# Attention start-up: when ring banks are first released, loading of the second quarter's keys and queries, order of early SP transfers, and the warm-up matmul count

A Trainium2 kernel in raw Bass, reviewed for correctness before it was run.

## The reference

~~~python
import numpy as np
import jax
import jax.numpy as jnp
def _softmax(x, axis=-1):
    return jax.nn.softmax(x, axis=axis)
def _gelu(x):
    return jax.nn.gelu(x, approximate=True)
def _silu(x):
    return jax.nn.silu(x)
def _sigmoid(x):
    return jax.nn.sigmoid(x)
def _layernorm(x, axis=-1, eps=1e-05):
    m = jnp.mean(x, axis=axis, keepdims=True)
    v = jnp.var(x, axis=axis, keepdims=True)
    return (x - m) / jnp.sqrt(v + eps)
def _scatter_add(tgt, idx, src, axis=0):
    return tgt.at[idx].add(src)
def _segment_sum(src, seg, n):
    return jax.ops.segment_sum(src, seg, n)
kernel_name = 'mk_xattn_ffn_d1_seqx_r4_e2babb'
def setup_inputs(seed: int=0):
    np.random.seed(seed)
    _w = jnp.asarray
    def _rec_inputs():
        import jax
        import jax.numpy as jnp
        _rk = jax.random.key(seed)
        x = -0.0002928 + 1 * jax.random.normal(jax.random.fold_in(_rk, 1), (8, 512, 256), jnp.float32)
        _lenS = 512 - jax.random.randint(jax.random.fold_in(_rk, 7), (8,), 0, max(1, 512 // 4) + 1, jnp.int32)
        _lenS2 = 1601 - jax.random.randint(jax.random.fold_in(_rk, 8), (8,), 0, max(1, 1601 // 4) + 1, jnp.int32)
        _ctx_1024P = jax.random.normal(jax.random.fold_in(_rk, 11), (8, 16, 256), jnp.float32)
        _ctx_1024c = jax.random.dirichlet(jax.random.fold_in(_rk, 511), 0.3 * jnp.ones((16,), jnp.float32), (8, 1601))
        _ctx_1024t = jnp.einsum('bsk,bkd->bsd', _ctx_1024c, _ctx_1024P)
        _ctx_1024t = _ctx_1024t * jax.lax.rsqrt(jnp.mean(jnp.square(_ctx_1024t)) + 1e-12) * 0.953939
        ctx_1024 = -1.39393e-06 + 0.999914 * (_ctx_1024t + 0.3 * jax.random.normal(jax.random.fold_in(_rk, 611), (8, 1601, 256), jnp.float32))
        return (x, ctx_1024)
    x, ctx_1024 = _rec_inputs()
    def _L0_xattn_setup():
        import jax, jax.numpy as jnp
        import numpy as np
        EMBED_DIM = 256
        NUM_HEADS = 16
        HEAD_DIM = EMBED_DIM // NUM_HEADS
        key = jax.random.key(seed)
        ks = jax.random.split(key, 7)
        B, S, E = (2, 512, EMBED_DIM)
        bound = float(np.sqrt(6.0 / (E + E)))
        mkw = lambda k: jax.random.uniform(k, (E, E), jnp.float32, -bound, bound)
        return {'query': jax.random.normal(ks[0], (B, S, E), jnp.float32), 'key': jax.random.normal(ks[1], (B, S, E), jnp.float32), 'value': jax.random.normal(ks[2], (B, S, E), jnp.float32), 'Wq': mkw(ks[3]), 'Wk': mkw(ks[4]), 'Wv': mkw(ks[5]), 'Wo': mkw(ks[6])}
    _L0_xattn_all = _L0_xattn_setup()
    _L0_xattn_in = {k: v for k, v in _L0_xattn_all.items() if k in ('Wq', 'Wk', 'Wv', 'Wo')}
    del _L0_xattn_all
    def _L0_ffn_setup():
        import jax, jax.numpy as jnp
        import numpy as np
        B, S, D = (4, 1024, 256)
        E, F_EXP = (16, 512)
        F_C = 2.0
        F_SH = 512
        key = jax.random.key(seed)
        ks = jax.random.split(key, 8)
        s = 0.02
        return {'hidden_states': jax.random.normal(ks[0], (B, S, D), jnp.float32), 'gate_w': jax.random.normal(ks[1], (E, D), jnp.float32) * s, 'Wg': jax.random.normal(ks[2], (E, F_EXP, D), jnp.float32) * s, 'Wu': jax.random.normal(ks[3], (E, F_EXP, D), jnp.float32) * s, 'Wd': jax.random.normal(ks[4], (E, D, F_EXP), jnp.float32) * s, 'Ws_g': jax.random.normal(ks[5], (F_SH, D), jnp.float32) * s, 'Ws_u': jax.random.normal(ks[6], (F_SH, D), jnp.float32) * s, 'Ws_d': jax.random.normal(ks[7], (D, F_SH), jnp.float32) * s}
    _L0_ffn_all = _L0_ffn_setup()
    _L0_ffn_in = {k: v for k, v in _L0_ffn_all.items() if k in ('gate_w', 'Wg', 'Wu', 'Wd', 'Ws_g', 'Ws_u', 'Ws_d')}
    del _L0_ffn_all
    return {'x': x, 'ctx_1024': ctx_1024, 'L0_xattn_Wq': _L0_xattn_in['Wq'], 'L0_xattn_Wk': _L0_xattn_in['Wk'], 'L0_xattn_Wv': _L0_xattn_in['Wv'], 'L0_xattn_Wo': _L0_xattn_in['Wo'], 'L0_ffn_gate_w': _L0_ffn_in['gate_w'], 'L0_ffn_Wg': _L0_ffn_in['Wg'], 'L0_ffn_Wu': _L0_ffn_in['Wu'], 'L0_ffn_Wd': _L0_ffn_in['Wd'], 'L0_ffn_Ws_g': _L0_ffn_in['Ws_g'], 'L0_ffn_Ws_u': _L0_ffn_in['Ws_u'], 'L0_ffn_Ws_d': _L0_ffn_in['Ws_d']}
def reference(x, ctx_1024, L0_xattn_Wq, L0_xattn_Wk, L0_xattn_Wv, L0_xattn_Wo, L0_ffn_gate_w, L0_ffn_Wg, L0_ffn_Wu, L0_ffn_Wd, L0_ffn_Ws_g, L0_ffn_Ws_u, L0_ffn_Ws_d):
    import jax
    import jax.numpy as jnp
    def _L0_xattn_ref(query, key, value, Wq, Wk, Wv, Wo):
        import jax, jax.numpy as jnp
        import numpy as np
        EMBED_DIM = 256
        NUM_HEADS = 16
        HEAD_DIM = EMBED_DIM // NUM_HEADS
        B, L, E = query.shape
        H, D = (NUM_HEADS, HEAD_DIM)
        scale = D ** (-0.5)
        q = (query @ Wq.T).reshape(B, L, H, D) * scale
        k = (key @ Wk.T).reshape(B, -1, H, D)
        v = (value @ Wv.T).reshape(B, -1, H, D)
        scores = jax.nn.sigmoid(jnp.einsum('blhd,bshd->bhls', q, k))
        o = jnp.einsum('bhls,bshd->blhd', scores, v).reshape(B, L, E)
        return o @ Wo.T
    def _L0_ffn_ref(hidden_states, gate_w, Wg, Wu, Wd, Ws_g, Ws_u, Ws_d):
        import jax, jax.numpy as jnp
        import numpy as np
        B, S, D = (4, 1024, 256)
        E, F_EXP = (16, 512)
        F_C = 2.0
        F_SH = 512
        b, s, d = hidden_states.shape
        e = gate_w.shape[0]
        cap = int(s * F_C / e)
        logits = jnp.einsum('bsd,ed->bse', hidden_states, gate_w)
        scores = jax.nn.softmax(logits, axis=-1).transpose(0, 2, 1)
        topk_w, topk_idx = jax.lax.top_k(scores, cap)
        x_tok = jnp.take_along_axis(hidden_states[:, None, :, :], topk_idx[..., None], axis=2)
        g = jnp.einsum('becd,efd->becf', x_tok, Wg)
        u = jnp.einsum('becd,efd->becf', x_tok, Wu)
        h = jax.nn.gelu(g, approximate=False) * u
        eo = jnp.einsum('becf,edf->becd', h, Wd) * topk_w[..., None]
        offs = (jnp.arange(b) * s)[:, None, None]
        flat_idx = (topk_idx + offs).reshape(-1)
        flat = jnp.zeros((b * s, d), hidden_states.dtype)
        flat = flat.at[flat_idx].add(eo.reshape(-1, d))
        out = flat.reshape(b, s, d)
        gs = jnp.einsum('bsd,fd->bsf', hidden_states, Ws_g)
        us = jnp.einsum('bsd,fd->bsf', hidden_states, Ws_u)
        shared = jnp.einsum('bsf,df->bsd', jax.nn.gelu(gs, approximate=False) * us, Ws_d)
        return out + shared
    x = x + _L0_xattn_ref(_layernorm(x, axis=-1), ctx_1024, ctx_1024, L0_xattn_Wq, L0_xattn_Wk, L0_xattn_Wv, L0_xattn_Wo)
    x = x + _L0_ffn_ref(_layernorm(x, axis=-1), L0_ffn_gate_w, L0_ffn_Wg, L0_ffn_Wu, L0_ffn_Wd, L0_ffn_Ws_g, L0_ffn_Ws_u, L0_ffn_Ws_d)
    return x
_drawn_inputs = setup_inputs
def setup_inputs(seed=0):
    import zlib
    import numpy as np
    out = dict(_drawn_inputs(seed))
    spreads = {}
    factors = {'L0_ffn_gate_w': 35.734,
     'L0_ffn_Wg': 39.435,
     'L0_ffn_Wu': 32.223,
     'L0_ffn_Wd': 33.429,
     'L0_ffn_Ws_g': 21.642,
     'L0_ffn_Ws_u': 8.0,
     'L0_ffn_Ws_d': 8.0}
    for name, (base, spread) in spreads.items():
        noise = np.random.default_rng([zlib.crc32(name.encode()), seed]).standard_normal(out[name].shape)
        drawn = base * np.exp(spread * noise) if base else spread * noise
        out[name] = jnp.asarray(drawn.astype(out[name].dtype))
    for name, factor in factors.items():
        out[name] = (out[name] * factor).astype(out[name].dtype)
    return out
~~~

## The kernel before

This version passed the check below.

Parts that the change does not touch are left out, as marked.

~~~python
from contextlib import ExitStack
import concourse.bass as bass
from concourse import mybir
from concourse.alu_op_type import AluOpType as ALU
F32 = mybir.dt.float32
F32R = mybir.dt.float32r
I32 = mybir.dt.int32
U32 = mybir.dt.uint32
ACT = mybir.ActivationFunctionType
AX_X = mybir.AxisListType.X
P = 128
B, S, D = 8, 512, 256
T = 1601
TP = T + 1
H, HD = 16, 16
KC = D // P
TT = S // P
NST = -(-T // P)
CHUNK = 512
NCH = -(-TP // CHUNK)
SCALE = HD ** -0.5
QUARTERS = 4 * B
QPB = 4 * NST
QUADS = QPB * B
GROUPS = 2 * NST
RING = 5
KEY_RING = 3
KEY_PART = (0, 1, 0)
QUERY_PART = (0, 0, 1)
STACK = HD * len(KEY_PART)
ROWS = P // 2
STACK_DMAS = 16 * 2 * len(KEY_PART)
TURN = 32
BLOCKS = P // TURN
PLACE_DMAS = 16 * BLOCKS ** 2
DIRECT_ROWS = 2
E, F, CAP = 16, 512, 64
FT = F // P
SETS = E + 1
UNITS = B + E
EPS = 1e-5
WQ, WK, WV, WO = range(4)
def key_rows(st):
    return min(P, T - P * st)
def chunk_of(kc):
    s0 = CHUNK * kc
    return s0, min(CHUNK, TP - s0), range(s0 // P, min(NST, (s0 + CHUNK) // P))
def quad_of(n):
    quarter, st = divmod(n, NST)
    return quarter // 4, quarter // 2 % 2, quarter % 2, st
BEFORE = [("T", 0, 0), ("T", 0, 1), ("K", 0, 0, 0), ("Q", 0, 0), ("V", 0, 0, 0), ("V", 0, 0, 1),
          ("K", 0, 1, 0), ("K", 0, 0, 1), ("V", 0, 1, 0), ("V", 0, 1, 1), ("K", 0, 1, 1)]
FIRST = BEFORE[:4]
BANK_AFTER = {("V", 0, 1, 0): ("T", 0, 0), ("V", 0, 1, 1): ("T", 0, 1), ("K", 0, 1, 1): ("K", 0, 1, 0)}
BY_ACT = [task for task in BEFORE if task[0] != "V"]
# ... lines 56 to 75 left out
OPENING = ("SSTSSWSSTWSSTSWSSTSWSSTSWSSSWWSSWSTTSSSWWSSTSWSSTSWSSSWWWSSTSWSSSWWSTSTSSWSSWSTSTSSWWSSSWW"
           "STSTSSWWSSSWWSTSWSSSWWSTSWSSTSWSSTSWSSTSWSSTSWSSTSWSSSWWSTTSTSWSSSWWSSSWWSSTSWSSSWWSSSWWSS")
EACH = ("SSWWSSTSWSSSWWSTSTSSWWSSTSSWSSSWWSSTSSWSSSWWSSTSWSSSWWSTSTSSWWSSSWWSSSWWSSTSWSSTSWSSSWWSTS"
        "WSSSWWSSSWWSTSWSSTSWSSTSWSSSWTWSSTSWSSTSWSSTSWSSSWWSTTSSWSTSWSSSWWSSSWWSSTSWSSSWWSSSWWSS")
CLOSING = ("SSSWWSSSWWSSTSSWSSSWWSSTSSWSSWSSWSSWSSWSWSSWSSWSSWSSWSSWSSWSSWSWSSWSSWSSWSWSSWSSWSSWSWSSWS"
           "SWSSWTSSWSSWSSWSSWSWSSWSSWSSWSSWSSWSSWSSWSSWSSWSSWSSWSSWSSWSSWSSWSSWSSWW")
def steps():
    out, pair, tile = [], 0, 0
    for b in range(B):
        mine, products = [], iter(beside(b))
        for what in (OPENING if b == 0 else EACH if b + 1 < B else CLOSING):
            if what == "S":
                mine.append(("S", pair))
                pair += 1
            elif what == "W":
                mine.append(("W", tile))
                tile += 1
            else:
                mine.append(("T", next(products)))
        assert next(products, None) is None
        out.append(mine)
    assert pair == 2 * QUADS and tile == QUADS
    return out
STEPS = steps()
ORDER = BEFORE + [which for b in range(B) for what, which in STEPS[b] if what == "T"]
AFTER = [("O", B - 1, 0), ("O", B - 1, 1), ("N", B - 1, 0), ("N", B - 1, 1), ("G", B - 1)]
ORDER += AFTER
COUNT = {task: i + 1 for i, task in enumerate(ORDER)}
KEY_ORDER = [task for task in ORDER if task[0] == "K"]
DIRECT = [("K", 0, 0, kc) for kc in range(NCH)]
WRITTEN = [task for task in KEY_ORDER if task not in DIRECT]
SLOTS = 3
FIRST_SLOT = 1
IN_RING = [which for b in range(B) for _, which in
           [s for s in STEPS[b] if s[0] == "S" or (s[0] == "T" and s[1][0] != "G")]]
SLOT = {x: (i + FIRST_SLOT) % SLOTS for i, x in enumerate(IN_RING)}
LEFT = {x: IN_RING[i - SLOTS] if i >= SLOTS else BEFORE[-1] for i, x in enumerate(IN_RING)}
HALVED = [task for task in IN_RING if not isinstance(task, int) and task[0] in "KQ"]
LAST_OF = {(b, kc): [t for t in ORDER if (t[0] == "K" and t[1::2] == (b, kc)) or t[:3] == ("V", b, kc)][-1]
           for b in range(B) for kc in range(NCH)}
def keys_loaded(quarter):
    slot = quarter % KEY_RING
    return STACK_DMAS * sum(q % KEY_RING == slot for q in range(1, quarter + 1))
def parts_written(buf, i):
    return 16 * len(WRITTEN[:i][buf::2])
def split_of(i):
    return i + 1 if i < 2 else 2 * i
class Count:
    def __init__(self):
        self.n = 0
    def up(self):
        self.n += 1
        return 1
    def now(self):
        return self.n
def piece(n, i):
    if n + 1 < UNITS:
        return i, slice(0, S)
    return i % FT, slice(S // 2 * (i // FT), S // 2 * (i // FT + 1))
def wait_past(engine, sem, value):
    if value > 0:
        engine.wait_ge(sem, value)
def build(nc, x, ctx_t, w_attn, gate_t, w_gu, w_d, out):
    with ExitStack() as keep:
        def sem(name):
            return keep.enter_context(nc.semaphore(name))
        def dram(name, shape, dt):
            return nc.dram_tensor(name, shape, dt, kind="Internal").ap()
        def sbuf(stack):
            return lambda name, shape, dt=F32: stack.enter_context(nc.sbuf_tensor(name, shape, dt))
        key_scr = [[dram(f"key_scr{p}{g}", (2, P, TP), F32) for g in range(2)] for p in range(2)]
        query_scr = [[dram(f"query_scr{p}{g}", (2, P, S), F32) for g in range(2)] for p in range(2)]
        resid_scr = dram("resid_scr", (B, P, TT, D), F32)
# ... lines 149 to 193 left out
        with ExitStack() as stage_a:
            sa = sbuf(stage_a)
            ctx_raw = [sa(f"ctx_raw{i}", [P, KC, CHUNK]) for i in range(2)]
            ctx_hi = sa("ctx_hi", [P, KC, CHUNK], F32R)
            ctx_lo = sa("ctx_lo", [P, KC, CHUNK], F32R)
            key_parts = [sa(f"key_parts{i}", [P, 2, CHUNK], F32R) for i in range(2)]
            query_parts = [sa(f"query_parts{i}", [P, 2, S], F32R) for i in range(2)]
            values = [sa("values0", [P, NST, 2, 4, 2 * HD])]
            values.append(sa("values1", [P, NST, 2, 4, 2 * HD]))
            keys = [sa(f"keys{i}", [P, 2, TP + 2], F32R) for i in range(KEY_RING)]
            queries = [sa(f"queries{i}", [P, 2, 2, S], F32R) for i in range(2)]
            with ExitStack() as early_stage:
                ctx_next = [sbuf(early_stage)(f"ctx_next{i}", [P, KC, CHUNK], F32R) for i in range(2)]
            probs = sa("probs", [P, RING, 4, S])
            ctx_tail = [sa(f"ctx_tail{i}", [P, KC, TP - CHUNK * (NCH - 1)], F32R) for i in range(2)]
            gate_out = sa("gate_out", [P, P])
            whole = sa("whole", [P, S])
# ... lines 211 to 241 left out
        score = [keep.enter_context(nc.psum_tensor(f"score{i}", [P, 2, S], F32)) for i in range(3)]
        acc = keep.enter_context(nc.psum_tensor("acc", [P, S], F32))
        misc = keep.enter_context(nc.psum_tensor("misc", [P, S], F32))
        sums_bank = [acc, misc]
        first_bank = dict(zip(BEFORE, (score[0][:, 0, :], score[0][:, 1, :], score[1][:, 0, :], score[2][:, 0, :],
                                       score[1][:, 1, :], score[2][:, 1, :], misc[:], acc[:],
                                       score[0][:, 0, :], score[0][:, 1, :], misc[:])))
# ... lines 249 to 258 left out
        gate_in = sem("gate_in")
        w_split = sem("w_split")
        gates_in = sem("gates_in")
        w_first_hi = sem("w_first_hi")
        w_late_lo = sem("w_late_lo")
        ctx_first_hi = sem("ctx_first_hi")
        ln_first = sem("ln_first")
        first_hi = sem("first_hi")
        first_queries_in = sem("first_queries_in")
        first_copies_in = sem("first_copies_in")
        mask_step = sem("mask_step")
        ctx_in = [sem(f"ctx_in{i}") for i in range(2)]
        ctx_split = sem("ctx_split")
        x_in = sem("x_in")
        x_again_in = sem("x_again_in")
        ln_step = sem("ln_step")
        xn_ready = sem("xn_ready")
        norm_ready = sem("norm_ready")
        norm_turned = sem("norm_turned")
        norm_placed = sem("norm_placed")
        norm_split = sem("norm_split")
        split_step = sem("split_step")
        misc_full = sem("misc_full")
        misc_copied = sem("misc_copied")
        direct_written = sem("direct_written")
        key_written = [sem(f"key_written{i}") for i in range(2)]
        first_keys_in = [sem(f"first_keys_in{i}") for i in range(NCH)]
        keys_in = [sem(f"keys_in{i}") for i in range(KEY_RING)]
        query_written = [sem(f"query_written{i}") for i in range(2)]
        queries_in = [sem(f"queries_in{i}") for i in range(2)]
        scores_done = sem("scores_done")
        probs_done = sem("probs_done")
        quad_done = sem("quad_done")
        acc_copied = sem("acc_copied")
        halves_added = sem("halves_added")
        o_split = sem("o_split")
        post_stored = sem("post_stored")
        nt_stored = sem("nt_stored")
        set_in = [sem(f"set_in{i}") for i in range(2)]
        set_hi = sem("set_hi")
        set_split = sem("set_split")
        tok_in = [sem(f"tok_in{i}") for i in range(2)]
        resid_read = [sem(f"resid_read{i}") for i in range(2)]
        g_full = sem("g_full")
        u_full = sem("u_full")
        gelu_done = sem("gelu_done")
        hidden_done = sem("hidden_done")
        hid_hi_done = sem("hid_hi_done")
        hid_split = sem("hid_split")
        d_full = sem("d_full")
        d_copied = sem("d_copied")
        scaled = sem("scaled")
        tok_full = sem("tok_full")
        tok_copied = sem("tok_copied")
        turned = sem("turned")
# ... lines 314 to 323 left out
        SHARED_OUT = 16 * (B // 2)
        W2 = (w_hi, w_lo)
        PRODUCTS = ((0, 0), (0, 1), (1, 0))
        FIRST_PRODUCTS = ((0, 0), (1, 0), (0, 1))
        STORE = 32
# ... lines 329 to 331 left out
        def _(sp):
# ... lines 333 to 341 left out
            def write_keys(task):
# ... lines 343 to 346 left out
                if task in DIRECT:
                    sp.dma_start(to, direct_parts[kc][:, :, 0:n].bitcast(F32)).then_inc(direct_written, 16)
                    return
                buf = WRITTEN.index(task) % 2
                sp.dma_start(to, key_parts[buf][:, :, 0:n].bitcast(F32)).then_inc(key_written[buf], 16)
            def keys_written(task):
                if task in DIRECT:
                    sp.wait_ge(direct_written, 16 * len(DIRECT))
                    return
                done = WRITTEN.index(task) + 1
                for buf in range(2):
                    wait_past(sp, key_written[buf], parts_written(buf, done))
            def read_keys(quarter, s0, n, arrived):
                b, half, e, _ = quad_of(NST * quarter)
                for j, part in enumerate(KEY_PART):
                    for g in range(2):
                        sp.dma_start(
                            keys[quarter % KEY_RING][stack_rows(j, g), :, s0:s0 + n].bitcast(F32),
                            key_scr[b % 2][half][part, scratch_rows(e, g), s0:s0 + n]
                            .rearrange("(r h) s -> r h s", r=HD)).then_inc(arrived, 16)
            def stack_keys(quarter):
                b, half, _, _ = quad_of(NST * quarter)
                keys_written(("K", b, half, NCH - 1))
                wait_past(sp, scores_done, GROUPS * (quarter - KEY_RING + 1))
                read_keys(quarter, 0, TP, keys_in[quarter % KEY_RING])
            def write_queries(b, half):
                sp.wait_ge(misc_copied, COUNT["Q", b, half])
                sp.dma_start(query_scr[b % 2][half].rearrange("j p s -> p j s"),
                             query_parts[half][:].bitcast(F32)).then_inc(query_written[half], 16)
            def stack_queries(b, half):
                sp.wait_ge(query_written[half], 16 * (b + half))
                wait_past(sp, scores_done, GROUPS * (4 * (b - 1) + 2 * half + 2))
                for j, part in enumerate(QUERY_PART):
                    for g in range(2):
                        for e in range(2):
# ... lines 382 to 385 left out
            def load_resid_a(b):
                if b:
                    sp.wait_ge(post_stored, STORE * b)
                else:
                    sp.wait_ge(direct_written, 16 * len(DIRECT))
                    sp.wait_ge(first_keys_in[2], STACK_DMAS)
                sp.dma_start(resid[:], x_rows[b]).then_inc(x_again_in, 16)
            def load_x(b):
                sp.wait_ge(misc_copied, COUNT["T", b - 1, KC - 1])
                sp.dma_start(xn[:], x_rows[b]).then_inc(x_in, 16)
# ... lines 396 to 400 left out
            def store_norm_t(b):
                if b + 1 < B:
                    sp.wait_ge(norm_split, b + 1)
                else:
                    sp.wait_ge(misc_copied, COUNT["N", b, KC - 1])
                for part, tile in enumerate((nt_hi, nt_lo)):
                    sp.dma_start(norm_t_scr[part][b], tile[:].bitcast(F32)).then_inc(nt_stored, 16)
            def place_gates(b):
# ... lines 409 to 412 left out
                                 ).then_inc(gates_in, 16)
            def place_keys(kc, parts=(0, 1)):
                s0, n, _ = chunk_of(kc)
                for j, part in enumerate(KEY_PART):
                    for g in range(2 if part in parts else 0):
                        sp.dma_start(
                            keys[0][stack_rows(j, g), :, s0:s0 + n].bitcast(F32),
                            direct_parts[kc][scratch_rows(0, g), part, 0:n].bitcast(F32)
                            ).then_inc(first_keys_in[kc], 16)
            def first_keys(kc):
                task = ("K", 0, 0, kc)
                if task in BEFORE:
                    sp.wait_ge(first_hi, BY_ACT.index(task) + 1)
                    place_keys(kc, (0,))
                    sp.wait_ge(misc_copied, COUNT[task])
                    place_keys(kc, (1,))
                else:
                    sp.wait_ge(misc_copied, COUNT[task])
                    place_keys(kc)
            def second_queries():
                sp.wait_ge(misc_copied, COUNT["Q", 0, 0])
                for j, part in enumerate(QUERY_PART):
                    for g in range(2):
                        sp.dma_start(queries[0][stack_rows(j, g), 1, :, :].bitcast(F32),
                                     query_parts[0][scratch_rows(1, g), part, :].bitcast(F32)
                                     ).then_inc(queries_in[0], 16)
            first_keys(0)
            write_keys(("K", 0, 1, 0))
            first_keys(1)
            write_keys(("K", 0, 1, 1))
            for kc in range(2):
                write_keys(("K", 0, 0, kc))
            load_x(1)
            for b in range(B):
                for what, which in STEPS[b]:
                    if what == "S" and which == 2 * QPB // 2:
                        load_resid_a(0)
                    if what == "S" and b:
                        q = which % (2 * QPB) / 2
                        if q == 0:
                            stack_queries(b, 1)
                            stack_keys(4 * b + 2)
                        if q == NST:
                            store_norm(b - 1)
                            stack_keys(4 * b + 3)
                        if q == 24:
                            store_norm_t(b - 1)
                            load_resid_a(b)
                    if what == "T":
                        task = which
                        if task[:3] == ("K", 0, 0):
                            first_keys(task[3])
                            write_keys(task)
                            if task[3] == NCH - 1:
                                second_queries()
                                stack_keys(1)
                        elif task[0] == "K":
                            write_keys(task)
                            if task == ("K", 0, 1, NCH - 1):
                                stack_keys(2)
                        elif task[0] == "Q":
                            write_queries(*task[1:])
                            if task[1] and task[2] == 0:
                                stack_queries(task[1], 0)
                        elif task[0] == "T" and task[2] == KC - 1 and task[1] + 1 < B:
                            load_x(task[1] + 1)
                        elif task == ("G", b - 1):
                            place_gates(b - 1)
                        if task == ("Q", 0, 1):
                            stack_queries(0, 1)
                        if task == ("V", 1, 0, 1):
                            stack_keys(3)
                        if task == ("K", b + 1, 1, NCH - 1):
                            stack_keys(4 * b + 4)
                            stack_keys(4 * b + 5)
            def load_weights(s, slot):
                sp.dma_start(gu_raw[slot][:].rearrange("p w k f -> p (w k) f"),
                             w_gu[s].rearrange("w (k p) f -> p (w k) f", p=P)
                             ).then_inc(set_in[slot], 16)
                sp.dma_start(d_raw[slot][:], w_d[s].rearrange("(t p) d -> p t d", p=P)
                             ).then_inc(set_in[slot], 16)
            def load_tokens(b):
                for part, tile in enumerate((tok_hi, tok_lo)):
                    sp.dma_start(tile[b % 2][:].bitcast(F32), norm_t_scr[part][b]).then_inc(tok_in[b % 2], 16)
            def load_resid(b):
                sp.dma_start(resid_in[b % 2][:], resid_scr[b]).then_inc(resid_read[b % 2], 16)
            sp.wait_ge(misc_copied, COUNT["V", B - 1, NCH - 1, 0])
            keys_written(KEY_ORDER[-1])
            for half in range(2):
                sp.wait_ge(query_written[half], 16 * (B - 1 + half))
# ... lines 503 to 769 left out
        def _(dve):
# ... lines 771 to 854 left out
            def query_chunk(task):
# ... lines 856 to 861 left out
                if (b, half) == (1, 0):
                    dve.wait_ge(first_queries_in, STACK_DMAS - 32)
                    dve.wait_ge(first_copies_in, 32)
                    dve.wait_ge(queries_in[0], STACK_DMAS)
                else:
                    wait_past(dve, query_written[half], 16 * (b - 1 + half))
# ... lines 868 to 892 left out
            def norm_apply(to, of, ready):
                dve.wait_ge(ln_step, ln.now())
                if to is norm:
                    dve.wait_ge(first_keys_in[1], STACK_DMAS)
                for t in range(TT):
                    last = dve.tensor_scalar(to[:, t, :], of[:, t, :], mv[:, t, 0:1], rs[:, t:t + 1],
                                             ALU.subtract, ALU.mult)
                last.then_inc(ready, 1)
            def first_sums(b):
                dve.wait_ge(x_in, 16 * (b + 1))
                norm_sums(xn)
            def acc_out(quarter):
                _, half, e, _ = quad_of(NST * quarter)
                bank = sums_bank[quarter % 2]
                dve.wait_ge(quad_done, NST * (quarter + 1))
                if e == 0:
                    wait_past(dve, o_split, quarter // 2)
                    dve.tensor_scalar(o_sum[:], bank[:], mine[:, 0:1], None, ALU.mult
                                      ).then_inc(acc_copied, 1)
                    return
                dve.wait_ge(acc_copied, quarter)
                dve.scalar_tensor_tensor(out=o_sum[:], in0=bank[:], scalar=mine[:, 1:2], in1=o_sum[:],
                                         op0=ALU.mult, op1=ALU.add).then_inc(acc_copied, 1)
                dve.wait_ge(acc_copied, quarter + 1)
                if quarter == 1:
                    dve.wait_ge(direct_written, 16 * len(DIRECT))
                    dve.wait_ge(first_keys_in[0], STACK_DMAS)
                    dve.wait_ge(first_keys_in[NCH - 1], STACK_DMAS)
                dve.tensor_copy(o_hi[:, half, :], o_sum[:]).then_inc(split_step, s.up())
                dve.wait_ge(split_step, s.now())
# ... lines 923 to 1267 left out
        def _(pe):
            ROW_TILES = [slice(ROWS * e, ROWS * (e + 1)) for e in range(2)]
# ... lines 1270 to 1280 left out
            def value_product(task, bank):
# ... lines 1282 to 1284 left out
                for i, st in enumerate(tiles[2 * two:2 * two + 2]):
                    n, s0 = key_rows(st), P * (st - tiles[0])
                    for j, (a, c) in enumerate(PRODUCTS):
                        for k in range(KC):
                            for e, rows in enumerate(ROW_TILES):
                                mm = pe.matmul(bank[0:n, e, D * i:D * (i + 1)],
                                               parts_of_ctx(b, kc)[a][rows, k, s0:s0 + n], W2[c][rows, WV, k, :],
                                               start=(j == 0 and k == 0), stop=(j == 2 and k == KC - 1))
                return mm
            def query_halves(half, bank):
                for j, (a, c) in enumerate(PRODUCTS):
                    for k in range(KC):
                        for e, rows in enumerate(ROW_TILES):
                            mm = pe.matmul(bank[:, e, :], W2[a][rows, WQ, k, P * half:P * (half + 1)],
                                           (nt_hi, nt_lo)[c][rows, k, :],
                                           start=(j == 0 and k == 0), stop=(j == 2 and k == KC - 1))
                return mm
            def turned_halves(tile, k, bank):
                for t in range(TT):
                    for e, rows in enumerate(ROW_TILES):
                        mm = pe.transpose(bank[:, e, ROWS * t:ROWS * (t + 1)], tile[rows, t, P * k:P * (k + 1)],
                                          ident[rows, rows])
                return mm
            def out_halves(b, t2, bank):
                pe.wait_ge(o_split, 2 * (b + 1))
                for t in range(2 * t2, 2 * t2 + 2):
                    for j, (a, c) in enumerate(PRODUCTS):
                        for g in range(2):
                            for e, rows in enumerate(ROW_TILES):
                                mm = pe.matmul(bank[:, e, D * (t % 2):D * (t % 2 + 1)],
                                               (o_hi, o_lo)[a][rows, g, P * t:P * (t + 1)], W2[c][rows, WO, g, :],
# ... lines 1316 to 1321 left out
            def out_product(b, t2):
                pe.wait_ge(o_split, 2 * (b + 1))
                for t in range(2 * t2, 2 * t2 + 2):
                    for j, (a, c) in enumerate(PRODUCTS):
                        for g in range(2):
                            mm = pe.matmul(misc[:, D * (t % 2):D * (t % 2 + 1)],
# ... lines 1328 to 1330 left out
            def gate_product(b):
# ... lines 1332 to 1334 left out
                else:
                    of = [(k, part[:, k, :].bitcast(F32).rearrange("p (t i q) -> p t i q", i=BLOCKS, q=TURN))
                          for part in (nt_hi, nt_lo) for k in range(KC)]
                for i, (k, tokens) in enumerate(of):
                    for t in range(TT):
                        mm = pe.matmul(misc[TURN * t:TURN * (t + 1), 0:P], gate[:, k, :], tokens[:, t, :, :],
                                       start=(i == 0), stop=(i == len(of) - 1))
                return mm
            def wait_slot(which):
                left = LEFT[which]
                if isinstance(left, int):
                    pe.wait_ge(probs_done, left + 1)
# ... lines 1347 to 1350 left out
            def whole_keys(task, bank):
                _, b, half, kc = task
                _, n, _ = chunk_of(kc)
                pe.wait_ge(ctx_split, split_of(NCH * b + kc))
                for j, (a, c) in enumerate(PRODUCTS):
                    for k in range(KC):
                        mm = pe.matmul(bank[:, 0:n], W2[a][:, WK, k, P * half:P * (half + 1)],
# ... lines 1358 to 1360 left out
            def whole_values(task, bank):
                _, b, kc, two = task
                pe.wait_ge(ctx_split, split_of(NCH * b + kc))
                tiles = chunk_of(kc)[2]
                for i, st in enumerate(tiles[2 * two:2 * two + 2]):
                    s0 = P * (st - tiles[0])
                    for j, (a, c) in enumerate(PRODUCTS):
                        for k in range(KC):
                            mm = pe.matmul(bank[:, D * i:D * (i + 1)], parts_of_ctx(b, kc)[a][:, k, s0:s0 + P],
# ... lines 1370 to 1377 left out
            def product(task):
                kind, b = task[:2]
                if task in FIRST:
                    pe.wait_ge(xn_ready, b + 1)
                    transposed(xn, task[2], first_bank[task]).then_inc(misc_full, 1)
                    return
                if task in IN_RING:
                    wait_slot(task)
                    bank = score[SLOT[task]]
# ... lines 1387 to 1395 left out
                elif kind == "O" and b + 1 < B:
                    if b == 0 and task[2] == 0:
                        pe.wait_ge(w_split, 3)
                        pe.wait_ge(gate_in, 16)
                    mm = out_halves(b, task[2], bank)
                elif kind == "O":
                    if task[2]:
                        pe.wait_ge(misc_copied, COUNT[task] - 1)
                    mm = out_product(b, task[2])
                elif kind == "N":
                    pe.wait_ge(misc_copied, COUNT[task] - 1)
                    pe.wait_ge(norm_ready, b + 1)
                    mm = transposed(norm, task[2], misc)
                else:
                    if b + 1 < B:
                        pe.wait_ge(acc_copied, 4 * (b + 1) + 2)
                    else:
                        pe.wait_ge(misc_copied, COUNT[task] - 1)
                    mm = gate_product(b)
                mm.then_inc(misc_full, 1)
            def scores(k):
                n, pair = divmod(k, 2)
                b, half, e, st = quad_of(n)
                quarter, rows = n // NST, key_rows(st)
                if pair == 0:
                    if quarter == 0 and st % (CHUNK // P) == 0:
                        pe.wait_ge(first_keys_in[P * st // CHUNK], STACK_DMAS)
                    if quarter and st == 0:
                        pe.wait_ge(keys_in[quarter % KEY_RING], keys_loaded(quarter))
                    if st == 0 and (e == 0 or quarter == 1):
                        wait_queries(b, half, e)
                wait_slot(k)
                for g in range(2):
                    of = slice(ROWS * g, ROWS * g + STACK)
                    mm = pe.matmul(score[SLOT[k]][0:rows, g, :],
                                   keys[quarter % KEY_RING][of, pair, P * st:P * st + rows],
                                   queries[half][of, e, pair, :], start=True, stop=True)
                mm.then_inc(scores_done, 1)
            def wait_queries(b, half, e):
                if (b, half, e) == (0, 0, 0):
                    pe.wait_ge(first_queries_in, STACK_DMAS - 32)
                    pe.wait_ge(first_copies_in, 32)
                elif half == 0:
                    pe.wait_ge(queries_in[0], 2 * STACK_DMAS * b + STACK_DMAS)
                else:
                    pe.wait_ge(queries_in[1], 2 * STACK_DMAS * (b + 1))
            def weighted_sum(n):
                b, half, e, st = quad_of(n)
                rows = key_rows(st)
                pe.wait_ge(probs_done, 2 * n + 2)
                if st == 0:
                    wait_past(pe, acc_copied, n // NST - 1)
                    if n // NST < 2:
                        pe.wait_ge(misc_copied, len(BEFORE))
                    if n // NST % 4 == 3 and b:
                        pe.wait_ge(misc_copied, COUNT["G", b - 1])
                if n < NST and st % 2 == 0:
                    pe.wait_ge(misc_copied, COUNT["V", 0, P * st // CHUNK, st // 2 % 2])
                if n % QPB == 0 and n:
                    pe.wait_ge(misc_copied, COUNT["V", b, NCH - 1, 0])
                for c in range(4):
                    mm = pe.matmul(sums_bank[n // NST % 2][32 * c:32 * (c + 1), :], values[b % 2][0:rows, st, half, c, :],
                                   probs[0:rows, (n + 1) % RING, c, :], start=(st == 0), stop=(st == NST - 1))
                mm.then_inc(quad_done, 1)
            def first_part(bank, w, of, j):
# ... lines 1461 to 1466 left out
            pe.wait_ge(const_ready, IDENTITY)
            for _ in range(EARLY):
                pe.matmul(misc[:, 0:P], ident[:], ident[:], start=True, stop=True)
            pe.wait_ge(w_first_hi, 1)
# ... lines 1471 to 1487 left out
            pe.wait_ge(w_late_lo, 2)
            for task in BEFORE[len(FIRST):]:
                early_product(task)
            for b in range(B):
# ... lines 1492 to 1499 left out
            def up(n, par, slot, quarters):
                for f in quarters:
                    of, cols = piece(n, f)
                    for w, bank, full in ((0, g_bank, g_full), (1, u_bank, u_full)):
                        wait_past(pe, (gelu_done, hidden_done)[w], FT * n + f - 1)
                        for j, (a, b) in enumerate(PRODUCTS):
                            for k in range(KC):
                                mm = pe.matmul(bank[:, f % 2, cols],
# ... lines 1508 to 1512 left out
            def down(n, par, slot):
                pe.wait_ge(hid_split, FT * (n + 1))
                for t2 in range(2):
# ... lines 1516 to 1519 left out
                    for t in range(2 * t2, 2 * t2 + 2):
                        for j, (a, b) in enumerate(PRODUCTS):
                            for f in range(FT):
                                mm = pe.matmul(d_bank[:, t2, D * (t % 2):D * (t % 2 + 1)],
# ... lines 1524 to 1527 left out
            def last_down(n, par, slot, t):
                pe.wait_ge(scaled, 2 * (n - B))
                for f in range(FT):
                    pe.wait_ge(hid_split, FT * n + FT * (t // 2) + (FT - 1 if f + 1 < FT else FT))
                    for j, (a, b) in enumerate(PRODUCTS):
                        mm = pe.matmul(last_bank[t], (hid_hi, hid_lo)[a][par][:, f, P * t:P * (t + 1)],
                                       (d_hi, d_lo)[b][slot][:, f, :],
# ... lines 1535 to 1558 left out
            for n in range(2, B):
# ... lines 1560 to 1576 left out
                if n == 6:
                    pe.wait_ge(soft_step, CHOICE_DONE)
                    for i, table in enumerate((top_row, top_w)):
                        pe.transpose(t_bank[i][:, 0:P], table[:].rearrange("p i c -> p (i c)"),
                                     ident[:]).then_inc(tok_full, tf.up())
                    assert tf.n == TABLES
                if n == B - 1:
                    pe.wait_ge(tok_copied, TABLES)
                    transpose_rows(0, 0)
                up(n, par, 0, (2, 3))
            def expert(e, par):
                n, slot = e + B, 1 - par
                pe.wait_ge(set_split, 2 * e + 3)
                if e < DIRECT_ROWS:
                    pe.wait_ge(tok_copied, TABLES + KC * e + KC)
                else:
                    pe.wait_ge(tok_split, e + 1 - DIRECT_ROWS)
                up(n, par, slot, (0, 1))
                if e + 1 < DIRECT_ROWS:
                    transpose_rows(e + 1, 1 - par)
                pe.wait_ge(set_split, 2 * e + 2)
                down(n - 1, 1 - par, 1 - slot)
                up(n, par, slot, (2, 3))
            for e in range(E):
                expert(e, e % 2)
            up(UNITS - 1, 1, 0, (4, 5))
            pe.wait_ge(set_split, 2 * SETS)
            last_down(UNITS - 1, 1, 0, 0)
            up(UNITS - 1, 1, 0, (6, 7))
            for t in range(1, TT):
                last_down(UNITS - 1, 1, 0, t)
IDENTITY = 4
EARLY = 20
SOFT_SUB = 2
SOFT_DONE = SOFT_SUB + E // 4 - 1 + 4
CHOICE_DONE = SOFT_DONE + 3 * (CAP // 8) + 3
TABLES = 4
def kernel(x, ctx_1024, L0_xattn_Wq, L0_xattn_Wk, L0_xattn_Wv, L0_xattn_Wo, L0_ffn_gate_w,
           L0_ffn_Wg, L0_ffn_Wu, L0_ffn_Wd, L0_ffn_Ws_g, L0_ffn_Ws_u, L0_ffn_Ws_d):
    import numpy as np
    import concourse.bacc as bacc
    from concourse.bass_utils import run_bass_kernel_spmd
    f32 = np.float32
    ctx_t = np.zeros((B, D, TP), f32)
    ctx_t[:, :, :T] = np.asarray(ctx_1024).transpose(0, 2, 1)
    gate_up = [np.stack([np.asarray(g).T, np.asarray(u).T]) for g, u in
               [(L0_ffn_Ws_g, L0_ffn_Ws_u)] + [(L0_ffn_Wg[e], L0_ffn_Wu[e]) for e in range(E)]]
    downs = [np.asarray(d).T for d in [L0_ffn_Ws_d] + [L0_ffn_Wd[e] for e in range(E)]]
    by_tile = lambda w: np.asarray(w).reshape(2, 2, 2, 2, HD, D).transpose(0, 3, 2, 4, 1, 5).reshape(D, D)
    arrays = {
        "x": np.asarray(x).reshape(B * S, D),
        "ctx_t": ctx_t,
        "w_attn": np.stack([w.T for w in (by_tile(L0_xattn_Wq), by_tile(L0_xattn_Wk),
                                    np.asarray(L0_xattn_Wv), np.asarray(L0_xattn_Wo))]),
        "gate_t": np.asarray(L0_ffn_gate_w).T,
        "w_gu": np.stack(gate_up),
        "w_d": np.stack(downs),
    }
    arrays = {k: np.ascontiguousarray(v) for k, v in arrays.items()}
    nc = bacc.Bacc("TRN2", target_bir_lowering=False, num_devices=1)
    args = [nc.dram_tensor(k, v.shape, mybir.dt.from_np(v.dtype), kind="ExternalInput").ap()
            for k, v in arrays.items()]
    out = nc.dram_tensor("out", (B * S, D), F32, kind="ExternalOutput").ap()
# ... lines 1640 to 1643 left out
~~~

## The change

The change shortens the opening of the attention stage. The first three users of the score ring each wait only for the copies that empty their own PSUM banks, not for the last of the opening products. The second quarter's keys are read back from DRAM in two pieces: the first 1024 columns as soon as their two chunks are written, the rest after the last chunk. The second quarter's queries are placed earlier, the next batch's `x` load moves behind the critical key transfers, and four warm-up matmuls are dropped.

~~~diff
--- before.py
+++ after.py
@@ -102,15 +102,17 @@
 ORDER += AFTER
 COUNT = {task: i + 1 for i, task in enumerate(ORDER)}
 KEY_ORDER = [task for task in ORDER if task[0] == "K"]
 DIRECT = [("K", 0, 0, kc) for kc in range(NCH)]
+AHEAD = 2 * CHUNK
 WRITTEN = [task for task in KEY_ORDER if task not in DIRECT]
 SLOTS = 3
 FIRST_SLOT = 1
 IN_RING = [which for b in range(B) for _, which in
            [s for s in STEPS[b] if s[0] == "S" or (s[0] == "T" and s[1][0] != "G")]]
 SLOT = {x: (i + FIRST_SLOT) % SLOTS for i, x in enumerate(IN_RING)}
-LEFT = {x: IN_RING[i - SLOTS] if i >= SLOTS else BEFORE[-1] for i, x in enumerate(IN_RING)}
+LEFT = {x: IN_RING[i - SLOTS] for i, x in enumerate(IN_RING) if i >= SLOTS}
+LEFT.update(zip(IN_RING, (("V", 0, 0, 0), ("V", 0, 0, 1), ("V", 0, 1, 1))))
 HALVED = [task for task in IN_RING if not isinstance(task, int) and task[0] in "KQ"]
 LAST_OF = {(b, kc): [t for t in ORDER if (t[0] == "K" and t[1::2] == (b, kc)) or t[:3] == ("V", b, kc)][-1]
            for b in range(B) for kc in range(NCH)}
 def keys_loaded(quarter):
@@ -282,8 +284,9 @@
         misc_copied = sem("misc_copied")
         direct_written = sem("direct_written")
         key_written = [sem(f"key_written{i}") for i in range(2)]
         first_keys_in = [sem(f"first_keys_in{i}") for i in range(NCH)]
+        second_keys_in = sem("second_keys_in")
         keys_in = [sem(f"keys_in{i}") for i in range(KEY_RING)]
         query_written = [sem(f"query_written{i}") for i in range(2)]
         queries_in = [sem(f"queries_in{i}") for i in range(2)]
         scores_done = sem("scores_done")
@@ -436,14 +439,14 @@
                         sp.dma_start(queries[0][stack_rows(j, g), 1, :, :].bitcast(F32),
                                      query_parts[0][scratch_rows(1, g), part, :].bitcast(F32)
                                      ).then_inc(queries_in[0], 16)
             first_keys(0)
+            second_queries()
             write_keys(("K", 0, 1, 0))
             first_keys(1)
             write_keys(("K", 0, 1, 1))
             for kc in range(2):
                 write_keys(("K", 0, 0, kc))
-            load_x(1)
             for b in range(B):
                 for what, which in STEPS[b]:
                     if what == "S" and which == 2 * QPB // 2:
                         load_resid_a(0)
@@ -461,12 +464,16 @@
                     if what == "T":
                         task = which
                         if task[:3] == ("K", 0, 0):
                             first_keys(task[3])
+                            if task[3] == 2:
+                                sp.wait_ge(direct_written, 32)
+                                read_keys(1, 0, AHEAD, second_keys_in)
                             write_keys(task)
                             if task[3] == NCH - 1:
-                                second_queries()
-                                stack_keys(1)
+                                load_x(1)
+                                keys_written(task)
+                                read_keys(1, AHEAD, TP - AHEAD, keys_in[1])
                         elif task[0] == "K":
                             write_keys(task)
                             if task == ("K", 0, 1, NCH - 1):
                                 stack_keys(2)
@@ -1419,9 +1426,11 @@
                 quarter, rows = n // NST, key_rows(st)
                 if pair == 0:
                     if quarter == 0 and st % (CHUNK // P) == 0:
                         pe.wait_ge(first_keys_in[P * st // CHUNK], STACK_DMAS)
-                    if quarter and st == 0:
+                    if quarter == 1 and st == 0:
+                        pe.wait_ge(second_keys_in, STACK_DMAS)
+                    if quarter and st == (AHEAD // P if quarter == 1 else 0):
                         pe.wait_ge(keys_in[quarter % KEY_RING], keys_loaded(quarter))
                     if st == 0 and (e == 0 or quarter == 1):
                         wait_queries(b, half, e)
                 wait_slot(k)
@@ -1605,9 +1614,9 @@
             up(UNITS - 1, 1, 0, (6, 7))
             for t in range(1, TT):
                 last_down(UNITS - 1, 1, 0, t)
 IDENTITY = 4
-EARLY = 20
+EARLY = 16
 SOFT_SUB = 2
 SOFT_DONE = SOFT_SUB + E // 4 - 1 + 4
 CHOICE_DONE = SOFT_DONE + 3 * (CAP // 8) + 3
 TABLES = 4
~~~

## The check

The check is the build for the chip, then a run in the instruction-level simulator with its race detector on. The run must end, and the outputs must be finite and agree with the reference within bounds. The ways it can end:

A. it passes
B. a data race: two accesses to the same memory (SBUF, PSUM or DRAM) that nothing orders, a PSUM bank conflict among them
C. a semaphore race: a wait that different increments can meet, or an increment or clear that is not ordered with a wait and can change what the wait sees
D. deadlock or hang: instructions wait on each other for ever, whether the build finds the cycle, the simulator stops, or the run times out
E. NaN or inf turns up in an output or on the way
F. wrong values: finite, but they differ from the reference by more than the check allows
G. a read of memory that was never written or still holds another tile's data, or an access out of bounds
H. the build refuses the kernel: no space, an operand or instruction that the hardware rules do not allow, or a check of the builder such as low-precision accumulation
I. the chip stops the program with an error

## The review, before the run

Constants: `NST` = 13, `NCH` = 4 (the last chunk has 66 columns), `STACK_DMAS` = 96, `GROUPS` = 26, `AHEAD` = 1024.

**Ring banks.** `SLOT` gives `IN_RING[0..2]` the tiles score[1], score[2] and score[0].
- `first_bank` puts K000 and V000 in score[1], counts 3 and 5. The new wait is 5.
- It puts Q00 and V001 in score[2], counts 4 and 6. The new wait is 6.
- It puts T00, T01, V010 and V011 in score[0], counts 1, 2, 9 and 10. The new wait is 10.

Each wait is the highest count in its tile. K011 sits in `misc` and K001 in `acc`; both stay protected by `pe.wait_ge(misc_copied, len(BEFORE))` in `weighted_sum`. The opening string begins `SST`, so the third entry is a product and takes the third wait. `BANK_AFTER` already treats `misc_copied` as the release of a bank, ACT's read included.

**probs over ctx_next.** `ctx_next` takes 8192 bytes per partition, exactly ring slot 0 of `probs`. `(n + 1) % RING` first uses that slot at n = 4. Those scores follow K011's matmul and W0's wait for 11 copies on PE. Only quads 0 and 1 (slots 1 and 2) can start before 11 copies are done. A hidden early view in those two slots would lose an implied order; none is shown.

**Second quarter's keys.**
- At K002, SP has issued only the K000 and K001 writes on `direct_written`. `sp.wait_ge(direct_written, 32)` therefore needs both complete, and K002's write is issued after the wait.
- `read_keys(1, 0, AHEAD, second_keys_in)` is 3 × 2 DMAs, 96 in all, equal to PE's wait.
- K002's write covers columns 1024–1535, disjoint from the read of 0–1023. Writes of different column chunks were already in flight together.
- The rest follows `keys_written(task)`, which waits for 64, and reads 578 columns with another 96 on `keys_in[1]`. `keys_loaded(1)` is 96.
- PE's st 0–7 touches columns 0–1023. At st = `AHEAD // P` = 8 it waits on `keys_in[1]`.
- The dropped `scores_done` wait in `stack_keys(1)` had value 26 × (1 − 3 + 1) < 0, so it did nothing.
- `stack_keys(4)` reuses keys[1] only after `scores_done` reaches 52, past every quarter 1 read.

**Second queries.** `second_queries` waits `misc_copied` ≥ 4, which covers Q00. It writes only `[..., 1, :, :]` while quarter 0 reads index 0. It adds 96 to `queries_in[0]`; PE waits for 96 at quarter 1, and `query_chunk` for (1, 0) waits for 96 before rewriting `query_parts[0]`. SP's wait for 4 stands before its wait for 7, and neither depends on a score product.

**Aliased early tiles.** `acc_out` and `load_resid_a` still wait for `direct_written` 64 and for their `first_keys_in`. DVE passes the 64 wait in quarter 1, before `norm` is first written. None of these waits used the old `keys_in[1]`.

**load_x(1).** This place deserves the least trust. It now runs after SP has seen K003 copied. `first_sums(1)` waits `x_in` ≥ 32 on DVE, and its call site is not shown. If that call preceded K003's copy in DVE order, SP and DVE would wait on each other for ever. K003 is needed before score pair 24, so it lies among the first seven products of `OPENING`. T(1, 0) belongs to the next batch and has no such deadline. A call close to T(1, 0) is safe. `load_x(2)` still follows T(1, 1), so the `x_in` counts keep their meaning.

**The rest.** `EARLY` only counts unsemaphored matmuls into `misc`; PE's own order keeps K010 behind them. One more semaphore is a small addition against the 256 on the core, of which some are reserved. No arithmetic, dtype or operand layout changes, and both key pieces are fully written before use.

Chances: A 0.79, B 0.06, C 0.02, D 0.08, E 0.01, F 0.01, G 0.02, H 0.01, I 0.00.

Forecast: A

## The result

The version passed the check. It also gave the right result on a Trainium2 chip.

## An earlier try

An earlier version of this change failed with a semaphore race:

~~~text
SemaphoreRace: SP (I-99) waits for semaphore $130 direct_written >= 32, which can be met by SP (I-86) (incremented it to 16), SP (I-88) (incremented it to 32) and also by SP (I-88) (incremented it to 32), SP (I-97) (incremented it to 48): on hardware the wait may pass after either.
~~~

From that version to this one:

~~~diff
--- before.py
+++ after.py
@@ -459,22 +459,22 @@
                             store_norm(b - 1)
                             stack_keys(4 * b + 3)
                         if q == 24:
                             store_norm_t(b - 1)
                             load_resid_a(b)
                     if what == "T":
                         task = which
                         if task[:3] == ("K", 0, 0):
                             first_keys(task[3])
-                            write_keys(task)
                             if task[3] == 2:
                                 sp.wait_ge(direct_written, 32)
                                 read_keys(1, 0, AHEAD, second_keys_in)
+                            write_keys(task)
                             if task[3] == NCH - 1:
                                 load_x(1)
                                 keys_written(task)
                                 read_keys(1, AHEAD, TP - AHEAD, keys_in[1])
                         elif task[0] == "K":
                             write_keys(task)
                             if task == ("K", 0, 1, NCH - 1):
                                 stack_keys(2)
                         elif task[0] == "Q":
~~~

## Which parts matter

Each of these was run through the same check:

- the change without its part at lines 465 to 468 (from `write_keys(task)`) of the kernel before: failed with a data race ("RaceCondition: Single-core race (core 0) / WRITE(queries0) without proper synchronization with prior op WRITE(queries0) that updates queries_in0 to 16, but this WRITE only waited on queries_in0 >= 0. Both are SDMA packets (numbered per (queue, engine) ring, over the whole run, in the order their producers registered them): prior is packets on HWDGE queue of SP (qSPDynamicHW) engines 0,1,2,3,4,5,6,7,8,9,10,11,12,13,14,15 (#12 on engine 0); current is packets on HWDGE queue of SP (qSPDynamicHW) engines 0,1,2,3,4,5,6,7,8,9,10,11,12,13,14,15 (#42 on engine 0")
- the change without its part at lines 1423 to 1609 (from `if quarter and st == 0:`) of the kernel before: passed the check

## Why

**The partial wait on `direct_written`.** This is the riskiest place, and a run decides it. In this version SP runs `sp.wait_ge(direct_written, 32)` and then `read_keys(1, 0, AHEAD, second_keys_in)`; only afterwards does it run `write_keys(task)` for K(0, 0, 2). At the wait, two DMAs have been issued on that semaphore, from `for kc in range(2)`. Two increments of 16 make exactly 32, so the wait can be met only when both chunks are written.

The earlier try had `write_keys(task)` above the wait. Its third write made 48 reachable, and the tool said the wait "can be met by" either set of increments.

The Trainium skill, "DMA: Bandwidth & Descriptors", gives the reason: a DMA's 16 arrives in parts from up to 16 engines, so a later DMA's early parts can fill an earlier DMA's count. Columns 0 to 1023 of `key_scr` could then be read before both chunks had landed. Moving one line cured it. The other shown waits on `direct_written` ask for `16 * len(DIRECT)` = 64, the total, so no partial mix can meet them.

**The second quarter's queries.** `second_queries()` now runs once, after `first_keys(0)`, behind `misc_copied` ≥ `COUNT["Q", 0, 0]` = 4. With the part at lines 465 to 468 left out, the old call stays beside the new one. The same rows of `queries[0]` are then written twice, and the second write "only waited on queries_in0 >= 0". That was reported as a data race. Moving a DMA means removing the old call in the same change. That version also never signals `second_keys_in`, on which PE waits; the race was reported first, so that hang was not run.

**The second quarter's keys on PE.** Each piece is 3 × 2 DMAs, 96 on its own semaphore. PE waits for `second_keys_in` at st 0 and for `keys_in[1]` at st 8. Stack tiles 0 to 7 end at column 1023, and the second piece starts at 1024.

With lines 1423 to 1609 as before, PE never waits on `second_keys_in`; it waits for `keys_in[1]` at st 0, and that passed too. A likely reason is that both pieces are issued by SP in order, with a slowest dimension of `HD` = 16, so each runs on all 16 engines. The same skill page says a semaphore increment lands only after every earlier write of its engine. The later piece's full count then covers the earlier piece. The run does not show that this is why it passed. It does show that this check does not need the new waits; by the code, they let quarter 1 start before the tail has arrived. Keeping the late wait at st 8 without `second_keys_in` would leave tiles 0 to 7 without a wait on their own piece's semaphore; that was not run.

**The first three ring users.** `LEFT.update` gives counts 5, 6 and 10. `first_bank` makes these the last copies out of score[1], score[2] and score[0]. A smaller count for score[0], such as the 9 of V(0, 1, 0), could let the third ring user overwrite V(0, 1, 1) before it is copied; that was not run. The waits for 5 and 6 may already be met on PE: `BANK_AFTER` puts K(0, 1, 1), which PE runs before the ring, behind the copy of K(0, 1, 0), count 7, though the code of `early_product` is left out.

**`load_x(1)`.** It now follows K(0, 0, 3) on SP. The run ended, so no engine needs batch 1's `x` before that point in a way that blocks K(0, 0, 3).

**Not settled.** No run isolates `LEFT`, the `load_x` move or `EARLY` by itself. With `EARLY` at 20 together with the old PE waits the check still passed, so 16 is not needed for correctness. Left-out lines hide where `direct_parts` lies and where `first_sums(1)` is called.

## On a chip

The kernel gave the right result on a Trainium2 chip, so the remaining question is timing that varies between runs, above all when each DMA engine lands its share. By the Trainium skill's DMA page, an intermediate count does not tell which bytes have landed, and a later DMA on the same semaphore can fill an earlier one's count; the DMA waits that the change adds, by the code shown, ask for the full count of what has been issued on their semaphore by then. How many chip runs were made is not shown.

## The review in hindsight

The forecast was right. The deciding step was "At K002, SP has issued only the K000 and K001 writes on `direct_written`", together with "K002's write is issued after the wait". That is the exact order in which this version differs from the earlier try, which failed with a semaphore race at this wait. The review counted which increments existed when the wait ran, rather than only comparing 32 with two writes.

It also counted the ring releases as 5, 6 and 10 from `first_bank`, and saw that the dropped `scores_done` wait in `stack_keys(1)` had a negative value and did nothing.

The place it trusted least, `load_x(1)`, held. It named the condition for a deadlock, DVE needing batch 1's `x` before K003's copy, and bounded K003 to the first seven products of `OPENING`. The call site of `first_sums(1)` is left out, so the small chance it kept for D was reasonable.

It checked that the count on `second_keys_in` was correct, which is what the forecast needed. The run with the old PE waits adds that this wait serves the earlier start: with the single wait on `keys_in[1]` at st 0 the check passed as well. No step of the review is contradicted by a run.

## What to carry to other kernels

When a wait asks for part of a DMA semaphore's final count, list every DMA on that semaphore that can have been issued by then and compare the sum with the value waited for. If the sum is larger, check whether parts of a later DMA can fill the count before an earlier one has landed. Ordering the issue of the next DMA on that semaphore after the wait, or giving it another semaphore, removes that mix. When a transfer is moved earlier, check that the old call is gone, because two unordered writes of the same rows are a race even when the data are equal. When one load is split over two semaphores, check each consumer trip against the piece it reads.
